# A change to a kernel

A Trainium2 kernel in raw Bass. Each change is traced through the code before it is run; then its result is given, and at the end why.

## The inputs

From the reference program:

~~~python
kernel_name = 'mk_adaln_ffn_d2_seqx_r4_59dd1c'
~~~

The reference program's inputs, by name, type and shape:

~~~text
x: float32 [8, 256, 512]
itok_Bx257_0_4111: int32 [8, 257]
itok_B_37_3939: int32 [8]
itok_B_0_6: int32 [8]
L0_cond_Wq: float32 [512, 512]
L0_cond_Wk: float32 [256, 512]
L0_cond_Wv: float32 [256, 512]
L0_cond_Wo: float32 [512, 512]
L0_cond_q_norm_scale: float32 [64]
L0_cond_k_norm_scale: float32 [64]
L0_cond_k_blocks: float32 [4112, 4, 16, 64]
L0_cond_v_blocks: float32 [4112, 4, 16, 64]
L0_ffn_gate_w: float32 [8, 512]
L0_ffn_W: float32 [512, 512]
L0_ffn_atoms: float32 [64, 4096]
L0_ffn_expert_atom_weights: float32 [8, 64]
L0_ffn_importance: float32 [8, 4096]
L0_ffn_mask_idx: int32 [4096]
L1_cond_W: float32 [512, 512]
L1_cond_A: float32 [8, 16, 512]
L1_cond_Bm: float32 [8, 512, 16]
L1_cond_scalings: float32 [8]
L1_ffn_gate_w: float32 [512, 8]
L1_ffn_fc1_w: float32 [8, 512, 512]
L1_ffn_fc1_b: float32 [8, 512]
L1_ffn_fc2_w: float32 [8, 512, 512]
L1_ffn_fc2_b: float32 [8, 512]
L1_ffn_alpha: float32 [8]
~~~

## The kernel

This version passes the check below. Parts that the changes do not touch are left out, as marked.

~~~python
import itertools
import numpy as np
import concourse.bass as bass
from concourse import mybir
from contextlib import ExitStack
F32 = mybir.dt.float32
BF16 = mybir.dt.bfloat16
I32 = mybir.dt.int32
ALU = mybir.AluOpType
ACT = mybir.ActivationFunctionType
AX = mybir.AxisListType.X
P = 128
NB, T, D = 8, 256, 512
N = NB * T
NT = N // P
KC = D // P
NH, NG, HD = 8, 4, 64
# ... lines 18 to 20 left out
WIN = 256
NJ = 2 * WIN
NC = NJ // P
KW = WIN + P
# ... lines 25 to 29 left out
NE = 8
NS = 4096
ST = NS // P
NTILE = (2 * N + NE * (P - 1)) // P
PAIRS = (NTILE + 1) // 2
FULL = 24
FP, REST = FULL // 2, NTILE - FULL
BOTH, LAST = (0, 1), tuple(range(NTILE - 2 * (PAIRS - 1)))
# ... lines 38 to 41 left out
DX = D + 4
DG = D + NE
RANK = 16
BIG = 1e30
KD = NG * HD
HEADS = (0, 2, 1, 3, 4, 6, 5, 7)
def words(region, off, dims, dt=F32, parts=P):
    n = int(np.prod(dims))
    a = region[0:parts, off:off + n]
    if dt != F32:
        a = a.bitcast(dt)
    if len(dims) == 1:
        return a
    names = "abcd"[:len(dims)]
    return a.rearrange(f"p ({' '.join(names)}) -> p {' '.join(names)}",
                       **{c: int(d) for c, d in zip(names[1:], dims[1:])})
def program(nc, d):
    ctx = ExitStack()
    with ctx:
# ... lines 61 to 67 left out
        R2 = sb("R2", [P, 16384])
        R3 = sb("R3", [P, NT * DX])
        R4 = sb("R4", [P, NT * DX])
        zero = words(R1, 0, [2048])
        wq = words(R1, 2048, [KC, D])
        tabq_a = words(R1, 4096, [NT, HD])
        tabq_b = words(R1, 5120, [NT, HD])
        rq_a = words(R1, 6144, [D])
        rq_b = words(R1, 6656, [D])
        sq_q = [words(R2, 5120 + D // 2 * s, [D // 2], BF16) for s in range(2)]
# ... lines 78 to 80 left out
        table_bc = words(R3, 0, [BLK + NB * NBLK + 24], I32)
        hits = words(R3, 2112, [NC, 3, NB * SW])
        jrow_i = words(R3, 6500, [NJ], I32)
        win = words(R3, 7012, [NB, SB])
        eqk = words(R3, 7276, [NB, 9])
        tmp9 = words(R3, 7348, [NB, 9])
        wr_blk = words(R3, 7420, [NB, SW])
# ... lines 88 to 95 stand in the diff
        tabk_b = words(R2, 6912, [NT, HD])
        imp = words(R2, 5632, [ST, NE])
        wgt = words(R2, 15872, [ST, NE + 1])
        eaw = words(R2, 8480, [P], F32, NE)
        ang = words(R2, 8960, [NT, HD // 2])
        ang2 = words(R2, 9472, [NT, HD // 2])
        xt = [words(region, base, [KC, 4 * P]) for region, base in ((R2, 10752), (R1, 8192), (R1, 10240))]
        kv_out = [words(R2, base, [D]) for base in (12800, 13312, 4096, 4608)]
        rk_a = words(R2, 13824, [KD])
        rk_b = words(R2, 14080, [KD])
        nrm = [words(R2, 14336 + KD * s, [KD]) for s in range(2)]
        sq = [words(R2, base, [KD]) for base in (14848, 15104, 5120, 5376)]
        sin_t = words(R2, 15360, [NT, HD // 2])
        cos_t = words(R2, 15872, [NT, HD // 2])
        k_t = [words(R2, 1024 * s, [2, NJ]) for s in range(2)]
        q_in = words(R2, 2048, [2, D])
        q_t = [words(R2, 3072 + 1024 * s, [4, T]) for s in range(2)]
        msk_s = [words(R2, 12800 + KW * s, [KW]) for s in range(4)]
        prob = [words(R2, 5888 + KW * s, [KW]) for s in range(4)]
        prob_t = [words(R2, base, [4, NJ // P - 1, P]) for base in (7424, 14336)]
        mask = words(R2, 8960, [2, KW])
        beyond = words(R2, 9728, [NJ])
        o_t = [words(R2, base, [KC, P]) for base in (10240, 15872)]
        stage = [words(R2, 10752 + 1024 * s, [1024]) for s in range(2)]
        w_o = words(R4, 0, [KC, DG])
        w0_t = words(R4, KC * DG, [KC, D])
        kv = [words(R4, KC * DG + 2048 + 2048 * s, [NC, D]) for s in range(2)]
        m_w = words(R1, 0, [KC, NE, D])
        a_rows = words(R3, 0, [NT, DX])
        xs_in = [words(R3, base, [DX]) for base in (0, DX, 2056, 2056 + DX)]
        xs_t = [words(R3, 1032 + 512 * s, [KC, P]) for s in range(2)]
        h_t = [words(R3, 2056 + 512 * s, [KC, P]) for s in range(2)]
        y_sb = [words(R3, 3088 + 512 * s, [D]) for s in range(2)]
        fc1_s = [words(R3, 4112 + 2048 * s, [KC, D]) for s in range(2)]
        yb = [words(R4, 512 * s, [D]) for s in range(2)]
        fc1 = words(R2, 0, [KC, NE, D])
        fc2 = words(R1, 0, [KC, NE, D])
        b2_bc = words(R4, 4096, [NE, D])
        x_row = [words(R3, 512 * s, [D]) for s in range(2)]
        y1 = [words(R3, 1024 + 512 * s, [D]) for s in range(2)]
        x1 = [words(R3, 3072 + 512 * s, [D]) for s in range(2)]
        x1_t = [words(R3, 4096 + 512 * s, [KC, P]) for s in range(2)]
        xa_t = [words(R3, 5120 + 128 * s, [P]) for s in range(2)]
        w1_t = words(R3, 5376, [KC, DG])
        lora_a = words(R3, 5376 + KC * DG, [KC, P])
        lora_b = sb("lora_b", [P, DG])
        zrow = sb("zrow", [P, DX])
        end_i = sb("end_i", [P, NE], I32)
        x2_rows = words(R4, 0, [NT, DX])
        ident = sb("ident", [P, P])
# ... lines 146 to 148 left out
        masks = sb("masks", [P, (KW + NJ) // 2])
        band = words(masks, 0, [KW // 2], BF16)
        jrow = words(masks, KW // 2, [NJ // 2], BF16)
        gate0 = sb("gate0", [P, KC, NE])
        gate1 = sb("gate1", [P, KC, NE])
        w1_g = sb("w1_g", [P, KC, NE])
# ... lines 155 to 157 left out
        lo = sb("lo", [P, NB])
# ... lines 159 to 169 left out
        gains = sb("gains", [P, 2, HD])
        inv_f = sb("inv_f", [P, HD // 2])
# ... lines 172 to 234 left out
        ex_r = edge[:].rearrange("p a b c -> p (a b c)")[:, 0:2 * PAIRS]
        row_i = sb("row_i", [P, NTILE], I32)
        tile_io = sb("tile_io", [P, REST])
        rest_c = [words(region, base, [REST, 2 * NE]) for region, base in ((R4, KC * DG + 2048), (R3, 3088))]
        rest_m = [words(region, base, [REST, 2 * NE]) for region, base in ((R4, KC * DG + 2304), (R3, 3344))]
        ps = ctx.enter_context(nc.psum_tensor("ps", [P, 8, 512], F32))
        rows_d = nc.dram_tensor("rows", [ROWS, DX], F32, kind="Internal").ap()
        def bank(b, dims=None):
# ... lines 243 to 246 left out
            a = ps[:, b, 0:n]
            if len(dims) == 1:
                return a
# ... lines 250 to 256 stand in the diff
        S2 = {}
        for name in ("mstage kvd kvc "
                     "l_tx l_xt l_mm l_ye l_st k_in k_tx k_xt k_w k_m1 k_hg k_m2 k_ye k_yb k_st "
                     "c_in c_x1 c_tx c_xt c_xa c_xe c_h c_x2 c_g c_st").split():
            S2[name] = sem2(name)
        S4 = {name: [sem(f"{name}_{i}") for i in range(4)] for name in ("x_in", "p1k", "l_in")}
# ... lines 263 to 265 left out
        USES = {"open": ("p0", "q0"),
                "first": ("q1", "p0", "ct0", "p1", "ct1", "q0", "k0", "k1"),
                "mid": ("a0", "q1", "h0", "p0", "a1", "p1", "h1", "q0", "k0", "k1", "rt"),
                "last": ("a0", "q1", "h0", "a1", "h1", "rt", "a2"),
                "after": ("h2", "rt")}
        NO, NF, NM, NL = (len(USES[k]) for k in ("open", "first", "mid", "last"))
        def uses(B):
            kind = "open" if B < 0 else "first" if B == 0 else "mid" if B < NB - 1 else "last" if B < NB else "after"
            base = 0 if B < 0 else NO if B == 0 else NO + NF + NM * (min(B, NB - 1) - 1) + (NL if B == NB else 0)
            return {x: base + n for n, x in enumerate(USES[kind])}
# ... lines 276 to 279 left out
        def zero_ends(eng, n, experts):
            eng.wait_ge(S["r_end"], n)
            for e in experts:
                end = eng.value_load(end_i[0:1, e:e + 1], min_val=0, max_val=ROWS - P * NE)
                eng.dma_start(rows_d[bass.ds(end, P), :], zrow[:]).then_inc(S["zrows"], 16)
        @block.sync
        def _(sp):
# ... lines 287 to 305 left out
            chunked = "(k p) n -> p k n"
# ... lines 307 to 309 left out
            sp.dma_start(wq, d["wqkv_t"].rearrange(chunked, p=P)[:, :, 0:D]).then_inc(S["w_q"], 16)
# ... lines 311 to 317 left out
            def zero_cells(n):
                sp.dma_start(mb[:, 2048 * n:2048 * (n + 1)], zero).then_inc(S["zdone"], 16)
            for t in range(NT):
                sp.wait_ge(S["p1o"], t + 1)
                sp.dma_start(np_v[:, t, :], kv_out[t % 4]).then_inc(S4["p1k"][t % 4], 16)
                if t == 0:
                    sp.dma_start(gate0[:], d["gate0_t"].rearrange(chunked, p=P)).then_inc(S["raw_dma"], 16)
# ... lines 325 to 334 stand in the diff
                if t == 6:
                    sp.dma_start(mask_bc, d["mask_idx"].partition_broadcast(P)).then_inc(S["mask_d"], 16)
                if t in (8, 10):
                    zero_cells(t // 2 - 4)
            a0, x0, a1 = (d[n].rearrange("(c p a) n -> c p (a n)", c=NB, p=P) for n in ("acc0", "x", "acc1"))
            mst = d["m_buf"][0:CELLS, :].rearrange("(k p r) e -> p k (r e)", k=KC, p=P)
            def fetch_m(m):
# ... lines 342 to 344 left out
            sp.wait_ge(S["s_dot"], 1)
            sp.wait_ge(S["pre_w"], 2)
            for k in range(KC):
                for x in range(2):
                    row = HD * (4 * (k // 2) + 2 * x + k % 2)
                    sp.dma_start(w_o[HD * x:HD * (x + 1), k, 0:D], d["wo_t"][row:row + HD, :]).then_inc(S["att_w"], 16)
            sp.dma_start(w0_t, d["w0_t"].rearrange(chunked, p=P)).then_inc(S["att_w"], 16)
            sp.wait_ge(S["s_pv"], 1)
            for n in range(2, 8):
# ... lines 354 to 359 stand in the diff
                for m in range(4 * b - 18, 4 * b - 16) if b in (5, 6) else (10, 11) if b == 7 else ():
                    sp.wait_ge(S["m_done"], m - 1)
                    fetch_m(m)
# ... lines 363 to 366 left out
                if b in (1, 2):
                    e = 4 * (b - 1)
                    sp.dma_start(xs_end[:, e:e + 4, :], zero[:, 0:DX].unsqueeze(1).broadcast_to([P, 4, DX])).then_inc(S["zdone"], 16)
                if b == 4:
                    sp.wait_ge(S["mscat"], 16 * ST)
# ... lines 372 to 402 left out
            with sp.Fori(0, FP // 2 - 1) as h:
# ... lines 404 to 406 left out
            sp.wait_ge(S["zrows"], 16 * NE)
            with sp.Fori(FP // 2 - 1, PAIRS // 2 - 2) as h:
                rows0(2 * h, 0)
                rows0(2 * h + 1, 2)
            rows0(PAIRS - 4, 0)
            rows0(PAIRS - 3, 2, LAST)
# ... lines 413 to 421 left out
            def x_io(c0, c1):
                with sp.Fori(c0, c1) as i:
# ... lines 424 to 440 left out
            with sp.Fori(0, FP - 1) as i:
                rows1(i)
            sp.wait_ge(S["q_ok"], 2)
            sp.wait_ge(S["zrows"], 32 * NE)
            with sp.Fori(FP - 1, PAIRS - 2) as i:
                rows1(i)
            rows1(PAIRS - 2, LAST)
        @block.gpsimd
        def _(po):
            po.iota(iot[:, 0:32], [[1, 32]], base=0, channel_multiplier=0)
            po.iota(iot[:, 32:33], [[0, 1]], base=0, channel_multiplier=1)
            po.iota(tile_ii, [[1, REST]], base=FULL, channel_multiplier=0)
            po.iota(jrow_i, [[1, NJ]], base=-WIN, channel_multiplier=0)
            po.memset(ident[:], 0.0)
# ... lines 455 to 457 left out
            po.affine_select(out=ident[:], in_=ident[:], compare_op=ALU.not_equal, fill=1.0, base=0,
# ... lines 459 to 467 left out
            po.affine_select(out=tri[:], in_=tri[:], compare_op=ALU.is_gt, fill=0.0, base=0,
                             pattern=[[1, P]], channel_multiplier=-1)
            po.affine_select(out=band[:], in_=band[:], compare_op=ALU.is_gt, fill=1.0, base=0,
                             pattern=[[1, KW]], channel_multiplier=-1)
            po.drain()
            po.affine_select(out=band[:], in_=band[:], compare_op=ALU.is_ge, fill=1.0, base=WIN,
                             pattern=[[-1, KW]], channel_multiplier=1)
            po.drain().then_inc(S["consts"], 1)
            chunked = "(k p) n -> p k n"
# ... lines 477 to 481 left out
            def inverse_roots(src, out, k):
                x, y, t = nw_x[:, 0:k], nw_y[:, 0:k], nw_t[:, 0:k]
                step(po.tensor_scalar(x, src, 1.0 / HD, RMS_EPS, ALU.mult, ALU.add))
# ... lines 485 to 498 left out
            def old_rows(b):
                for c in range(2):
                    col = c * NB + b
                    po.indirect_dma_start(out=kv[b % 2][:, c, :], out_offset=None, in_=d["kv_pool"],
                                          in_offset=bass.IndirectOffsetOnAxis(ap=old_idx[:, col:col + 1], axis=0)
                                          ).then_inc(S2["kvc"][b % 2], 16)
            def new_rows(b):
                po.wait_ge(S["idx_n"], 1 if b < 2 else 2 if b < 5 else 3)
                for c in (2, 3):
                    col = c * NB + b
                    po.indirect_dma_start(out=kv[b % 2][:, c, :], out_offset=None, in_=d["new_kv"],
                                          in_offset=bass.IndirectOffsetOnAxis(ap=new_idx[:, col:col + 1], axis=0)
# ... lines 511 to 515 left out
            def over_rows(b):
                po.wait_ge(S2["kvc"][b % 2], 32 * (b // 2 + 1))
                for c in range(2):
                    col = c * NB + b
                    po.indirect_dma_start(out=kv[b % 2][:, c, :], out_offset=None, in_=d["new_kv"],
                                          in_offset=bass.IndirectOffsetOnAxis(ap=new_idx[:, col:col + 1], axis=0),
# ... lines 522 to 526 left out
            def cells(t):
                if t:
                    po.wait_ge(S["mscat"], 16 * t)
                po.indirect_dma_start(out=d["m_buf"],
                                      out_offset=bass.IndirectOffsetOnAxis(ap=cell_i[:, t:t + 1], axis=0),
                                      in_=tot[:, t, :], in_offset=None, compute_op=ALU.add
                                      ).then_inc(S["mscat"], 16)
# ... lines 534 to 542 left out
            po.wait_ge(S["delta"], 1)
# ... lines 544 to 547 left out
            po.wait_ge(S["cell_ok"], 1)
            po.wait_ge(S["zdone"], 16 * 9)
# ... lines 550 to 575 left out
            po.wait_ge(S["zdone"], 16 * 11)
            for b in (NB - 2, NB - 1):
                po.wait_ge(S["r_slot"], b + 1)
                for t in (2 * b, 2 * b + 1):
                    if t == NT - 1:
                        po.wait_ge(S["e_row"], 2)
# ... lines 582 to 612 left out
        def _(pe):
            def chunks(out, lhs, rhs, first=True, last=True):
                for k in range(KC):
                    m = pe.matmul(out, lhs(k), rhs(k), start=(k == 0 and first), stop=(k == KC - 1 and last))
                return m
            def turn4(out, src):
# ... lines 619 to 625 stand in the diff
                    pe.wait_ge(S4["x_in"][t // 4], 16)
                wait(pe, S["kv_nr"], t - 7)
                chunks(ps[:, t % 8, :], lambda k: xt[t // 4 % 3][:, k, t % 4 * P:(t % 4 + 1) * P], lambda k: wkv[:, k, :]).then_inc(S["kv_mm"], 1)
            bk, bc = S["bk"], S["bc"]
            def turn_k4(out, s, p):
                for c in range(NC):
                    m = pe.transpose(out[:, c * P:(c + 1) * P], kv[s][:, c, p * P:(p + 1) * P], ident[:])
                return m
            def queries(t, b):
                pe.wait_ge(S["xq"], 16 * (t // 2) + 16)
                return chunks(ps[:, b, :], lambda k: xq[:, k, t % 2 * P:(t % 2 + 1) * P], lambda k: wq[:, k, :])
            def project_q(at, t):
                wait(pe, bc, at[f"p{t % 2}"])
                queries(t, 0).then_inc(bk, 1)
            def turn_q(at, t):
                qt = t % 2
                pe.wait_ge(S["q_rp"], t + 1)
                wait(pe, bc, at[f"q{qt}"])
                turn4(ps[:, 0, :], q_in[:, qt, :]).then_inc(bk, 1)
            def turn_k(at, p, s):
                wait(pe, bc, at[f"k{p}"])
                turn_k4(ps[:, 0, :], s, p).then_inc(bk, 1)
            def dots(B, j, s):
                wait(pe, S["s_mx"], 16 * B + 2 * j - 2)
                for u in (2 * j, 2 * j + 1):
                    qt, h = u // NH, HEADS[u % NH]
                    g = h // 2
                    base, p, jj = 64 * (g % 2), g // 2, (g // 2) * 2 + h % 2
                    pe.matmul(ps[:, 2 + u % 4, 0:KW], q_t[s][base:base + 64, jj, qt * P:(qt + 1) * P],
                              k_t[s][base:base + 64, p, qt * P:qt * P + KW], start=True, stop=True).then_inc(S["s_dot"], 1)
            def turn_p(B, u):
                wait(pe, S["s_sc"], 16 * B + u + 1)
                wait(pe, S["s_pe"], 16 * B + u - 1)
                for c in range(3):
                    m = pe.transpose(ps[:, 6 + u % 2, c * P:(c + 1) * P], prob[u % 4][:, c * P:(c + 1) * P], ident[:])
                m.then_inc(S["s_pt"], 1)
            def mix(B, m, s):
# ... lines 663 to 666 left out
                for c in range(3):
                    for x in range(2):
                        g = NG + 2 * (m % 2) + x
                        n = pe.matmul(ps[HD * x:HD * (x + 1), 1, KC // 2 * P * (m % 2):KC // 2 * P * (m % 2 + 1)].rearrange("p (i q) -> p i q", q=P),
                                      kv[s][:, qt + c, g * HD:(g + 1) * HD], prob_t[m % 2][:, x::2, c, :], start=(c == 0), stop=(c == 2))
                n.then_inc(S["s_pv"], 1)
            def half(x, b):
                lo, hi = (0, D // 2) if x[0] == "a" else (D // 2, DG)
                return chunks(ps[:, b, 0:hi - lo], lambda k: o_t[int(x[1]) % 2][:, k, :], lambda k: w_o[:, k, lo:hi])
            def project(at, x, outs):
                wait(pe, S["s_ot"], outs)
                wait(pe, bc, at[x])
                half(x, 0).then_inc(bk, 1)
            at_v = atoms.rearrange("a (p t) -> a t p", t=ST)
            def cell_deltas():
                pe.wait_ge(S["pre_c"], 1)
# ... lines 683 to 686 left out
                        m = pe.matmul(ps[64 * y:64 * y + 64, 6 + y, t * NE:(t + 1) * NE], at_v[64 * y:64 * y + 64, t, :],
                                      eaw_t[64 * y:64 * y + 64, :], start=True, stop=True)
                m.then_inc(S["delta"], 1)
            def cell_sums(at, x):
                pe.wait_ge(S["eqa"], ST // 4)
                pe.wait_ge(bc, at[f"ct{x}"])
                for t in range(ST // 2):
                    m = pe.matmul(ps[:, 0, t * (NE + 1):(t + 1) * (NE + 1)], eq_all[:, ST // 2 * x + t, :], wgt[:, ST // 2 * x + t, :],
                                  start=True, stop=True)
                m.then_inc(bk, 1)
            def count(at, n):
                wait(pe, S["r_sel"], n)
                wait(pe, bc, at["rt"])
                sel = selb16[:].rearrange("p t e -> p (t e)")
                pe.matmul(ps[:, 0, 0:2 * NE], tri[:], sel, start=True, stop=True)
                pe.matmul(ps[:, 0, 2 * NE:4 * NE], ones[:], sel, start=True, stop=True).then_inc(bk, 1)
            def gates0():
                pe.wait_ge(S["pre_c"], 1)
# ... lines 705 to 717 stand in the diff
                    if j == 0 and first:
                        pe.wait_ge(bc, uses(-1)["q0"] + 1)
                        pe.wait_ge(S["o_kc"], 2)
                        pe.wait_ge(S["q_rp"], 2)
                    elif j == 0:
                        pe.wait_ge(bc, uses(B - 1)["k1"] + 1)
                        if B == 1:
                            pe.wait_ge(S["att_w"], 16 * (2 * KC + 1))
                    if j == NH // 2:
                        pe.wait_ge(bc, at["q1"] + 1)
# ... lines 728 to 732 left out
                    if j == 2 and not last:
                        project_q(at, 2 * B + 2)
                    if j == 4 and not last:
                        project_q(at, 2 * B + 3)
                    if j == 4 and last:
                        project(at, "h1", 2 * B)
                    if j == 6 and not last:
# ... lines 740 to 749 stand in the diff
                    for u in (2 * j - 2, 2 * j - 1):
                        if u >= 0 or not first:
                            turn_p(B if u >= 0 else B - 1, u % 16)
                    if j == 1 and not first:
# ... lines 754 to 764 left out
                    if j == 6 and not last:
# ... lines 766 to 769 left out
                    if j == 7 and last:
                        project(at, "a2", 2 * B + 1)
            opening = uses(-1)
            pe.wait_ge(S["w_q"], 16)
            pe.wait_ge(S["kv_nr"], NT - 6)
            pe.wait_ge(S["eaw_ok"], 1)
            pe.transpose(ps[:, 1, 192:192 + NE], eaw, ident[0:NE, 0:NE]).then_inc(S["pre_w"], 1)
# ... lines 777 to 783 stand in the diff
            pe.wait_ge(S2["kvd"][0], 64)
            for p in range(2):
# ... lines 786 to 791 stand in the diff
            mix(NB - 1, 3, 1)
# ... lines 793 to 799 stand in the diff
                pe.wait_ge(load, landed)
                wait(pe, done[s], i)
                turn4(ps[:, s, :], x).then_inc(turned[s], 1)
# ... lines 803 to 806 left out
            def layer0(h, odd, now, after):
                i = 2 * h + odd
                es = [pe.value_load(ex_i[0:1, bass.ds(2 * i + s, 1)], min_val=0, max_val=NE - 1) for s in now]
                for s in now:
                    pe.wait_ge(S2["l_xt"][s], i + 1)
                    wait(pe, S2["l_ye"][s], i)
                    chunks(ps[:, 2 + s, :], lambda k: xs_t[s][:, k, :], lambda k: m_w[:, k, es[s], :]
                           ).then_inc(S2["l_mm"][s], 1)
                    if s in after:
                        turn_x0(i + 1, h + odd, 2 - 2 * odd, s)
            for s in range(2):
                turn_x0(0, 0, 0, s)
            with pe.Fori(0, FP // 2) as h:
                layer0(h, 0, BOTH, BOTH)
                layer0(h, 1, BOTH, BOTH)
            pe.wait_ge(S["q_ok"], 1)
            with pe.Fori(FP // 2, PAIRS // 2 - 1) as h:
                layer0(h, 0, BOTH, BOTH)
# ... lines 825 to 830 stand in the diff
                pe.wait_ge(S2["c_x1"][s], i + 1)
                wait(pe, S2["c_xt"][s], i)
                turn4(ps[:, s, :], x1[s]).then_inc(S2["c_tx"][s], 1)
# ... lines 834 to 839 left out
            def linear(i, first, more):
                for s in range(2):
# ... lines 842 to 845 left out
                    chunks(ps[:, 2 + s, 0:P], lambda k: lora_a[:, k, :], lambda k: x1_t[s][:, k, :]).then_inc(S2["c_xa"][s], 1)
                for s in range(2):
                    wait(pe, S2["c_x2"][s], i)
                    chunks(ps[:, 4 + s, 0:D // 2], lambda k: x1_t[s][:, k, :], lambda k: w1_t[:, k, 0:D // 2], last=False)
# ... lines 850 to 852 left out
                    pe.matmul(ps[:, 4 + s, 0:D // 2], xa_t[s], lora_b[:, 0:D // 2], start=False, stop=True).then_inc(S2["c_h"][s], 1)
                    chunks(ps[:, 6 + s, 0:DG - D // 2], lambda k: x1_t[s][:, k, :], lambda k: w1_t[:, k, D // 2:DG], last=False)
                    pe.matmul(ps[:, 6 + s, 0:DG - D // 2], xa_t[s], lora_b[:, D // 2:DG], start=False, stop=True
# ... lines 856 to 858 left out
            for s in range(2):
                turn_x1(0, s)
            linear(0, True, True)
# ... lines 862 to 871 stand in the diff
            def layer1(i, now, after):
                es = [pe.value_load(ex_i[0:1, bass.ds(2 * i + s, 1)], min_val=0, max_val=NE - 1) for s in now]
                for s in now:
# ... lines 875 to 877 left out
                    for c in range(KC):
                        m = chunks(ps[:, 2 + s, c * P:(c + 1) * P], lambda k: fc1_s[s][:, k, c * P:(c + 1) * P],
# ... lines 880 to 883 left out
                for s in now:
                    pe.wait_ge(S2["k_hg"][s], i + 1)
                    wait(pe, S2["k_yb"][s], i)
                    chunks(ps[:, 6 + s, :], lambda k: h_t[s][:, k, :], lambda k: fc2[:, k, es[s], :]
                           ).then_inc(S2["k_m2"][s], 1)
            for s in range(2):
                turn_x2(0, s)
            with pe.Fori(0, FP) as i:
                layer1(i, BOTH, BOTH)
            pe.wait_ge(S["q_ok"], 2)
            with pe.Fori(FP, PAIRS - 2) as i:
                layer1(i, BOTH, BOTH)
            layer1(PAIRS - 2, BOTH, LAST)
            layer1(PAIRS - 1, LAST, ())
        @block.scalar
        def _(ac):
            chunked = "(k p) n -> p k n"
            ac.dma_start(wkv, d["wqkv_t"].rearrange(chunked, p=P)[:, :, D:2 * D]).then_inc(S["w_kv"], 16)
# ... lines 902 to 913 left out
            def squares(t):
                ac.wait_ge(S["kv_mm"], t + 1)
                wait(ac, S["rst"], 2 * (t // 2) - 2)
                for h in range(NG):
                    c = ac.activation(sq[t % 4][:, h * HD:(h + 1) * HD], ps[:, t % 8, h * HD:(h + 1) * HD], ACT.Square, accum_out=ss[:, t % 4, h:h + 1])
                c.then_inc(S["kv_sq"], 1)
            def scaled(t):
# ... lines 921 to 925 left out
                for h in range(NG):
                    ac.activation(nrm[t % 2][:, h * HD:(h + 1) * HD], ps[:, t % 8, h * HD:(h + 1) * HD], ACT.Copy, scale=rstd[:, t % 4, h:h + 1])
                wait(ac, S4["p1k"][t % 4], 16 * (t // 4))
                ac.activation(kv_out[t % 4][:, KD:D], ps[:, t % 8, KD:D], ACT.Copy).then_inc(S["kv_nr"], 1)
            for t in range(2):
                squares(t)
            for n in range(NT // 2):
# ... lines 933 to 935 left out
                if n == NT // 2 - 1:
                    ac.wait_ge(S["pre_w"], 1)
                    ac.activation(eaw_t[:], ps[:, 1, 192:192 + NE], ACT.Copy).then_inc(S["pre_c"], 1)
                for t in (2 * n, 2 * n + 1):
                    scaled(t)
            bk, bc = S["bk"], S["bc"]
            def copy_bank(b, dst):
                return ac.activation(dst, ps[:, b, :] if len(dst.shape) == 2 else ps[:, b, :].rearrange("p (a b) -> p a b", b=P),
                                     ACT.Copy)
            def out_of(use, dst):
                wait(ac, bk, use + 1)
                copy_bank(0, dst).then_inc(bc, 1)
            def squares_of(t, b):
                wait(ac, S["q_nw"], t // 2)
                for h in range(NH):
                    c = ac.activation(sq_q[t % 2][:, h * HD:(h + 1) * HD], ps[:, b, h * HD:(h + 1) * HD], ACT.Square,
                                      accum_out=ssq[:, t % 2 * NH + h:t % 2 * NH + h + 1])
                c.then_inc(S["q_ss"], 1)
            def squares_q(at, t):
                ac.wait_ge(bk, at[f"p{t % 2}"] + 1)
                squares_of(t, 0)
            def row_low(at, x, t):
                wait(ac, bk, at[x] + 1)
                ac.activation(a_rows[:, t, 0:D // 2], ps[:, 0, 0:D // 2], ACT.Copy).then_inc(bc, 1)
# ... lines 960 to 964 left out
            def evac(B, u):
                wait(ac, S["s_pt"], 16 * B + u + 1)
                wait(ac, S["s_pv"], 4 * B + u // 4 - 1)
                ac.activation(prob_t[u // 4 % 2][:, u % 4].rearrange(flat), ps[:, 6 + u % 2, 0:KW], ACT.Copy).then_inc(S["s_pe"], 1)
# ... lines 969 to 972 left out
            def o_out(B, qt, read):
                wait(ac, bk, read)
                wait(ac, S["s_pv"], 4 * B + 2 * qt + 2)
                copy_bank(1, o_t[qt].rearrange(flat)).then_inc(S["s_ot"], 1)
            def period(B, s, mid, first, last):
                at = uses(B)
                for j in range(NH):
                    if j == 1:
                        q_out(at, 1, s)
                    if j == 2 and not first:
                        o_out(B - 1, 1, uses(B - 1)["h1"] + 1 if B > 1 else 0)
# ... lines 984 to 987 left out
                    if j == 6 and not last:
                        q_out(at, 0, 1 - s)
                    if j == 7 and not last:
                        k_out(at, 1, 1 - s)
                    for u in (2 * j, 2 * j + 1):
                        expo(B, u)
                    if j == 0 and not first:
# ... lines 995 to 1003 stand in the diff
                        squares_q(at, 2 * B + 3)
                    if j == 6 and not last:
                        k_out(at, 0, 1 - s)
# ... lines 1007 to 1009 left out
            opening = uses(-1)
# ... lines 1011 to 1019 left out
            evac(NB - 1, 15)
            o_out(NB - 1, 1, uses(NB - 1)["h1"] + 1)
            ac.wait_ge(S["e_lg"], 1)
# ... lines 1023 to 1028 stand in the diff
            fc1_v = d["fc1"].rearrange("e (k p) n -> p k e n", p=P)
            def load_fc(dst, src, m, pieces, signal):
                k, n = m // pieces, NE // pieces
                e = slice(n * (m % pieces), n * (m % pieces + 1))
                ac.dma_start(dst[:, k, e], src[:, k, e]).then_inc(signal, 16)
            def layer0(i, slots=BOTH):
                for s in slots:
                    ac.wait_ge(S2["l_tx"][s], i + 1)
                    wait(ac, S2["l_mm"][s], i)
# ... lines 1038 to 1054 stand in the diff
                ac.wait_ge(S2["l_st"][s], 16 * ((NTILE + 1 - s) // 2))
            fc2_v = d["fc2"].rearrange("e (k p) n -> p k e n", p=P)
            def turned(i, s):
                ac.wait_ge(S2["c_tx"][s], i + 1)
                wait(ac, S2["c_h"][s], i)
                ac.activation(x1_t[s].rearrange(flat), ps[:, s, :], ACT.Copy).then_inc(S2["c_xt"][s], 1)
            def x2_out(i, s):
                ac.wait_ge(S2["c_h"][s], i + 1)
                ac.activation(x2_rows[:, 2 * i + s, 0:D // 2], ps[:, 4 + s, 0:D // 2], ACT.Copy)
                ac.wait_ge(S2["c_g"][s], i + 1)
                ac.activation(x2_rows[:, 2 * i + s, D // 2:D], ps[:, 6 + s, 0:D // 2], ACT.Copy)
                if s == 0:
                    ac.wait_ge(S["r_sel"], NB + i)
                ac.activation(lg[:, s, :], ps[:, 6 + s, D // 2:DG - D // 2], ACT.Copy).then_inc(S2["c_x2"][s], 1)
# ... lines 1069 to 1081 left out
            for i in range(KC):
                outs(i)
                load_fc(fc2, fc2_v, 2 * i, 2, S["fc2_d"])
                load_fc(fc2, fc2_v, 2 * i + 1, 2, S["fc2_d"])
            with ac.Fori(KC, NT // 2 - 1) as i:
# ... lines 1087 to 1091 left out
            ac.wait_ge(S["b1_p"], 1)
            ac.activation(b1_t.rearrange(flat), ps[:, 4, 0:NE * KC], ACT.Copy)
            ac.drain()
            ac.wait_ge(S["r_ok"], 2)
            ac.wait_ge(S["fc1_d"], 64 * KC)
            def weights(i, s):
                e = ac.value_load(ex_i[0:1, bass.ds(2 * i + s, 1)], min_val=0, max_val=NE - 1)
                wait(ac, S2["k_m1"][s], i)
                ac.activation(fc1_s[s], fc1[:, :, e, :], ACT.Copy).then_inc(S2["k_w"][s], 1)
# ... lines 1101 to 1114 left out
            with ac.Fori(0, FP - 1) as i:
                gelu(i, BOTH, BOTH)
            ac.wait_ge(S["q_ok"], 2)
            with ac.Fori(FP - 1, PAIRS - 2) as i:
                gelu(i, BOTH, BOTH)
            gelu(PAIRS - 2, BOTH, LAST)
            gelu(PAIRS - 1, LAST, ())
        @block.vector
        def _(ve):
            TT, TS, CP = ve.tensor_tensor, ve.tensor_scalar, ve.tensor_copy
# ... lines 1125 to 1136 left out
            TT(ang, pos[:].unsqueeze(2).broadcast_to([P, NT, HD // 2]), inv_f[:].unsqueeze(1).broadcast_to([P, NT, HD // 2]), ALU.mult)
# ... lines 1138 to 1170 left out
            CP(lo[:], ints[:, 8:16])
# ... lines 1172 to 1178 left out
            hh = HD // 2
# ... lines 1180 to 1182 left out
            def tables(w, a, b):
                for h in range(2):
                    TT(a[:, :, h * hh:(h + 1) * hh], cos_t, gains[:, w, h * hh:(h + 1) * hh].unsqueeze(1).broadcast_to([P, NT, hh]), ALU.mult)
                TT(b[:, :, 0:hh], sin_t, gains[:, w, hh:HD].unsqueeze(1).broadcast_to([P, NT, hh]), ALU.mult)
                TT(b[:, :, hh:HD], sin_t, gains[:, w, 0:hh].unsqueeze(1).broadcast_to([P, NT, hh]), ALU.mult)
# ... lines 1188 to 1198 left out
            def index_work():
# ... lines 1200 to 1213 left out
                TS(off[:], lo[:], part[:, 2:3], None, ALU.add)
# ... lines 1215 to 1218 left out
                TT(eqk, iof[:, 0:9].unsqueeze(1).broadcast_to([P, NB, 9]), carry[:].unsqueeze(2).broadcast_to([P, NB, 9]), ALU.is_equal)
# ... lines 1220 to 1226 left out
                TT(wr_tok, iof[:, 0:SW].unsqueeze(1).broadcast_to([P, NB, SW]), first[:].unsqueeze(2).broadcast_to([P, NB, SW]), ALU.add)
# ... lines 1228 to 1235 left out
                TS(wr_tok, iof[:, 0:SW].unsqueeze(1).broadcast_to([P, NB, SW]), float(BLK), float(BLK), ALU.mult, ALU.add)
                ve.drain()
                TT(wr_tok, wr_tok, lo[:].unsqueeze(2).broadcast_to([P, NB, SW]), ALU.subtract)
                TS(ntf[0][:], iof[:, 0:NB], float(T), None, ALU.mult)
                ve.drain()
                TT(wr_tok, wr_tok, ntf[0][:].unsqueeze(2).broadcast_to([P, NB, SW]), ALU.add)
                TT(edge[:, 0], off[:].unsqueeze(2).broadcast_to([P, NB, NB]), lo[:].unsqueeze(1).broadcast_to([P, NB, NB]), ALU.is_ge)
# ... lines 1243 to 1247 left out
                TT(fidx[:, 0:2], fidx[:, 0:2], off[:].unsqueeze(1).broadcast_to([P, 2, NB]), ALU.add)
# ... lines 1249 to 1252 left out
                for b0, b1 in ((0, 2), (2, 5), (5, 8)):
                    nb, bs = b1 - b0, slice(b0, b1)
                    hv = hits[:, :, 0:nb, :]
                    for c in range(NC):
                        TT(hv[:, c], blk[:, c, bs].unsqueeze(2).broadcast_to([P, nb, NB * SW]),
                           wr_blk.rearrange("p b s -> p (b s)").unsqueeze(1).broadcast_to([P, nb, NB * SW]), ALU.is_equal)
                    ve.drain()
                    yield
                    for c in range(NC):
                        TT(hv[:, c], hv[:, c], wr_tok.rearrange("p b s -> p (b s)").unsqueeze(1).broadcast_to([P, nb, NB * SW]), ALU.mult)
# ... lines 1263 to 1276 left out
                    TT(bv, bv, off[:, bs].unsqueeze(1).broadcast_to([P, NC, nb]), ALU.add)
# ... lines 1278 to 1287 left out
            def rope(src, ra, rb_, a, b, heads, t):
                sv = src.rearrange("p (h x d) -> p h x d", x=2, d=hh)
                bv = rb_.rearrange("p (h x d) -> p h x d", x=2, d=hh)
                TT(ra.rearrange("p (h d) -> p h d", d=HD), src.rearrange("p (h d) -> p h d", d=HD),
                   a[:, t, :].unsqueeze(1).broadcast_to([P, heads, HD]), ALU.mult)
                for y in range(2):
                    last = TT(bv[:, :, y], sv[:, :, 1 - y], b[:, t, y * hh:(y + 1) * hh].unsqueeze(1).broadcast_to([P, heads, hh]), ALU.mult)
                return last
# ... lines 1296 to 1303 left out
            def rope_q(t):
                ve.wait_ge(S["q_ss"], t + 1)
                last = rope(ps[:, 2 if t == 1 else 0, :], rq_a, rq_b, tabq_a, tabq_b, NH, t)
                if t != 1:
                    last.then_inc(S["bc"], 1)
                ve.drain()
                if t > 1:
                    ve.wait_ge(S["bk"], uses(t // 2 - 1 - (1 - t % 2))[f"q{t % 2}"] + 1)
                TT(q_in[:, t % 2, :], rq_a, rq_b, ALU.add).then_inc(S["q_rp"], 1)
                ve.drain()
            def sparse_eq(first, last):
                if first == 0:
                    ve.wait_ge(S["mask_d"], 16)
                for c in range(first, last):
                    t = slice(4 * c, 4 * c + 4)
                    TT(eq_all[:, t], mask_bc.rearrange("p (s t) -> p t s", t=ST)[:, t], ms_f[:, t].unsqueeze(2).broadcast_to([P, 4, P]),
                       ALU.is_equal).then_inc(S["eqa"], 1)
            index = index_work()
            next(index)
            def key_roots(n):
# ... lines 1324 to 1331 left out
                step(TS(x, ss[:, r].rearrange(flat), 1.0 / HD, RMS_EPS, ALU.mult, ALU.add))
# ... lines 1333 to 1339 left out
            for n in range(NT // 2):
                if n == NT // 2 - 2:
                    key_roots(NT // 2 - 1)
                for x in range(2):
                    rope_k(2 * n + x)
                if n in (0, 1, 2, 3, 4):
                    next(index)
                if n in (2, 4):
                    next(index)
                if n == 5:
                    tables(0, tabq_a, tabq_b)
            sparse_eq(0, 4)
            def cell_weights():
                ve.wait_ge(S["mark_ok"], 1)
                CP(wgt[:, :, NE], mark_w[:, 0:1].broadcast_to([P, ST]))
                TS(mark_w[:, 1:2], mark_w[:, 0:1], 1.8, None, ALU.mult)
                ve.wait_ge(S["delta"], 1)
                for x in range(2):
                    half = slice(64 * x, 64 * x + 64)
                    TT(wgt[half, :, 0:NE], ps[half, 6 + x, 0:ST * NE].rearrange("p (t e) -> p t e", e=NE), imp[half], ALU.mult)
                ve.drain().then_inc(S["wgt_ok"], 1)
            def take_cells(x):
                ve.wait_ge(S["bk"], uses(0)[f"ct{x}"] + 1)
# ... lines 1363 to 1365 left out
                TS(dup[:, half], sums_v[:, :, NE], mark_w[:, 1:2], None, ALU.is_ge).then_inc(S["bc"], 1)
            def move_cells():
# ... lines 1368 to 1378 left out
                ve.drain().then_inc(S["cell_ok"], 1)
            bk, bc = S["bk"], S["bc"]
# ... lines 1381 to 1385 left out
            def build_mask(qt):
                ve.scalar_tensor_tensor(mask[:, qt, :], beyond[:, qt * P:qt * P + KW], -BIG, band[:], ALU.mult, ALU.min)
                ve.drain()
            def tops(B, j):
# ... lines 1390 to 1392 left out
                wait(ve, S["s_dot"], 16 * B + 2 * j + 2)
# ... lines 1394 to 1397 left out
                for u in (2 * j, 2 * j + 1):
                    ve.tensor_tensor_reduce(out=msk_s[u % 4], in0=ps[:, 2 + u % 4, 0:KW], in1=mask[:, u // NH, :],
# ... lines 1400 to 1408 left out
            def row_high(at, x, t, half):
                wait(ve, bk, at[x] + 1)
                CP(a_rows[:, t, D // 2:D], ps[:, 0, 0:D // 2])
                TS(lg[:, half, :], ps[:, 0, D // 2:DG - D // 2], 50.0, -50.0, ALU.min, ALU.max).then_inc(bc, 1)
            def add_cells():
                for m in range(16):
                    k, r = KC - 1 - m // 4, P * (m % 4)
                    for q in range(2):
# ... lines 1417 to 1422 left out
                        add = TT(m_w[:, k, e, r:r + P], stage[m % 2].rearrange("p (r e) -> p e r", e=NE)[:, e],
                                 w0_t[:, k, r:r + P].unsqueeze(1).broadcast_to([P, 4, P]), ALU.add)
# ... lines 1425 to 1427 left out
            def b3(a):
                return a.unsqueeze(2).broadcast_to([P, 2, NE])
            def rb(a):
                return a.unsqueeze(1).broadcast_to([P, 2, NE])
            def choose(layer):
# ... lines 1433 to 1457 left out
                if layer == 1:
                    TT(t3.rearrange("p c t e -> p (c t) e"), chosen_e[:].rearrange("p c t e -> p (c t) e"),
                       alpha_bc[:].unsqueeze(1).broadcast_to([P, 4, NE]), ALU.mult)
# ... lines 1461 to 1463 left out
            def place(rows, t, layer, pre, tot_b, done):
# ... lines 1465 to 1478 left out
                TT(t3, chosen_e[:], t1[:].unsqueeze(1).broadcast_to([P, 2, 2, NE]), ALU.mult)
# ... lines 1480 to 1492 left out
            def place0(at, t):
                wait(ve, bk, at["rt"] + 1)
                ve.memset(junk[:, 3:4], 0.0)
                return place(a_rows, t, 0, ps[:, 0, 0:2 * NE], ps[:, 0, 2 * NE:4 * NE], (bc, 1))
            def ends():
                ve.drain()
                CP(end_i[:], run[:])
                ve.drain().then_inc(S["r_end"], 1)
# ... lines 1501 to 1560 left out
            def period(B, s, mid, first, last):
                at = uses(B)
                for j in range(NH):
# ... lines 1564 to 1601 left out
                    if j == 7 and last:
                        wait(ve, bk, at["a2"] + 1)
                        CP(a_rows[:, 2 * B, 0:D // 2], ps[:, 0, 0:D // 2]).then_inc(bc, 1)
# ... lines 1605 to 1638 left out
            ve.wait_ge(S["e_in"], 1)
            TS(lg[:, 1, :], ps[:, 2, D // 2:DG - D // 2], 50.0, -50.0, ALU.min, ALU.max).then_inc(S["e_lg"], 1)
# ... lines 1641 to 1827 left out
~~~

## The check

Each version is built for the chip and then run in the instruction-level simulator with its race detector on. The run must end, and the outputs must be finite and agree with the reference within bounds. A version can fail by a data race, a semaphore race, a deadlock, NaN or inf, wrong values, a read of memory that it has not written, or a refusal by the build. The simulator fills memory that was never written with NaN and refuses most reads of bytes that still belong to an earlier tile.

## Change 1, to the kernel above

~~~diff
--- before.py
+++ after.py
@@ -88,8 +88,8 @@
         wr_tok = words(R3, 7556, [NB, SW])
         tile_ii = words(R3, 7700, [REST], I32)
         raw_wo = words(R4, 0, [KC, D])
-        raw_w1 = words(R4, 2048, [KC, D])
-        raw_b = words(R3, 7740, [KC, P])
+        raw_w1 = [words(R2, base, [KC // 2, D]) for base in (0, 3072)]
+        raw_b = words(R2, 2048, [KC, P])
         atoms = words(R4, KC * DG + 4096, [NS // 2])
         wkv = words(R2, 0, [KC, D])
         tabk_a = words(R2, 5888, [NT, HD])
@@ -250,7 +250,7 @@
             return a.rearrange("p (a b) -> p a b", b=int(dims[-1]))
         S = {}
         for name in ("rope_d gain_d p0_dma table_d imp_d mask_d atoms_d w_kv w_q raw_dma consts zero_ok rope_in rope_r idx_ok idx_n eaw_in imp_s eaw_ok mark_in mark_ok "
-                     "delta wgt_ok eqa cell_ok pre_w pre_c b1_p zdone r_end zrows mscat bk bc e_in e_lg e_row "
+                     "delta wgt_ok eqa cell_ok pre_w pre_c raw1 gates_w b1_p zdone r_end zrows mscat bk bc e_in e_lg e_row "
                      "s_dot s_mx s_exp s_sc s_pt s_pe s_pv s_ot m_done att_w kv_mm kv_sq kv_nr rst rst_l step p1r p1o o_p1 o_k o_kc q_ss q_nw q_rp xq "
                      "r_sel r_slot r_ok q_ok l_f l_ex l_mt k_mt r_l r_lexp acc_z xs_sc x2_sc w5 w1_ok b1_d b2_d fc1_d fc2_d c_rt c_rtc").split():
             S[name] = sem(name)
@@ -325,10 +325,6 @@
                     sp.dma_start(gate1[:], d["gate1"].rearrange(chunked, p=P)).then_inc(S["raw_dma"], 16)
                 if t == 1:
                     sp.dma_start(raw_wo, d["wo"].rearrange(chunked, p=P)).then_inc(S["raw_dma"], 16)
-                if t == 2:
-                    sp.dma_start(raw_w1, d["w1"].rearrange(chunked, p=P)).then_inc(S["raw_dma"], 16)
-                if t == 3:
-                    sp.dma_start(raw_b, d["b_o"].rearrange(chunked, p=P)).then_inc(S["raw_dma"], 16)
                 if t in (4, 5):
                     x = t - 4
                     sp.dma_start(atoms[64 * x:64 * x + 64, :], d["atoms"][:, NS // 2 * x:NS // 2 * (x + 1)]).then_inc(S["atoms_d"], 16)
@@ -354,6 +350,12 @@
                 zero_cells(n)
             sp.dma_start(d["m_buf"][CELLS:CELLS + P, :], zero[:, 0:NE]).then_inc(S["zdone"], 16)
             for b in range(NB):
+                if b == NB - 1:
+                    sp.wait_ge(S["s_dot"], 16 * b)
+                    sp.wait_ge(S["bc"], uses(b - 1)["k1"] + 1)
+                    for x in range(2):
+                        sp.dma_start(raw_w1[x], d["w1"].rearrange(chunked, p=P)[:, KC // 2 * x:KC // 2 * (x + 1)]).then_inc(S["raw1"], 16)
+                    sp.dma_start(raw_b, d["b_o"].rearrange(chunked, p=P)).then_inc(S["raw1"], 16)
                 if b + 2 < NB:
                     sp.wait_ge(S["bk"], uses(b)["p1"] + 1)
                     load_q(b + 2)
@@ -619,7 +621,13 @@
                 for k in range(KC):
                     m = pe.transpose(out[:, k * P:(k + 1) * P], src[:, k * P:(k + 1) * P], ident[:])
                 return m
+            def idle(n, b, lo=0):
+                blocks = 4 - lo // P
+                for _ in range(n):
+                    pe.matmul(ps[:, b, lo:].rearrange("p (a b) -> p a b", b=P), ident[:],
+                              ident[:].unsqueeze(1).broadcast_to([P, blocks, P]), start=True, stop=True)
             pe.wait_ge(S["consts"], 1)
+            idle(6, 7)
             pe.wait_ge(S["w_kv"], 16)
             for t in range(NT):
                 if t % 4 == 0:
@@ -705,13 +713,17 @@
                 for k in range(KC):
                     for x in range(2):
                         col = HD * (4 * (k // 2) + 2 * x + k % 2)
-                        chunks(ps[HD * x:HD * (x + 1), 1, k * NE:(k + 1) * NE], lambda o: raw_wo[:, o, col:col + HD],
-                               lambda o: gate0[:, o, :])
-            def gates1():
-                for k in range(KC):
-                    chunks(ps[:, 1, 64 + k * NE:64 + (k + 1) * NE], lambda o: raw_w1[:, o, k * P:(k + 1) * P],
-                           lambda o: gate1[:, o, :])
-                chunks(ps[:, 1, 128:128 + NE], lambda o: raw_b[:, o, :], lambda o: gate1[:, o, :]).then_inc(S["pre_w"], 1)
+                        m = chunks(ps[HD * x:HD * (x + 1), 1, k * NE:(k + 1) * NE], lambda o: raw_wo[:, o, col:col + HD],
+                                   lambda o: gate0[:, o, :])
+                m.then_inc(S["pre_w"], 1)
+            def gate_w1(k):
+                if k == 0:
+                    pe.wait_ge(S["raw1"], 16 * 3)
+                chunks(ps[:, 6, KW + k * NE:KW + (k + 1) * NE], lambda o: raw_w1[o // 2][:, o % 2, k * P:(k + 1) * P],
+                       lambda o: gate1[:, o, :])
+            def gate_b():
+                chunks(ps[:, 6, KW + KC * NE:KW + (KC + 1) * NE], lambda o: raw_b[:, o, :], lambda o: gate1[:, o, :]
+                       ).then_inc(S["gates_w"], 1)
             def period(B, s, mid, first, last):
                 at = uses(B)
                 for j in range(NH):
@@ -740,10 +752,12 @@
                         turn_q(at, 2 * B + 2)
                     if j == 7 and not last:
                         turn_k(at, 1, 1 - s)
+                    if j in (3, 6) and last:
+                        gate_w1(j // 3 - 1)
                     if j == 7 and last:
+                        gate_w1(2)
                         count(at, B)
                     if j == 1 and first:
-                        gates1()
                         pe.wait_ge(S["wgt_ok"], 1)
                     if j == 3 and first:
                         pe.wait_ge(S["pre_c"], 2)
@@ -777,7 +791,7 @@
             project_q(opening, 0)
             pe.wait_ge(S["kv_nr"], NT - 5)
             queries(1, 2).then_inc(S["o_p1"], 1)
-            pe.wait_ge(S["raw_dma"], 16 * 5)
+            pe.wait_ge(S["raw_dma"], 16 * 3)
             gates0()
             cell_deltas()
             turn_q(opening, 0)
@@ -786,6 +800,7 @@
                 turn_k4(ps[:, 3 + p, :], 0, p).then_inc(S["o_k"], 1)
             periods(pe, period)
             at = uses(NB)
+            gate_w1(3)
             for u in (14, 15):
                 turn_p(NB - 1, u)
             project(at, "h2", 2 * NB - 1)
@@ -793,7 +808,9 @@
             pe.wait_ge(S["s_ot"], 2 * NB)
             half("h1", 2).then_inc(S["e_in"], 1)
             half("a1", 3).then_inc(S["e_in"], 1)
+            gate_b()
             count(at, NB)
+            idle(15, 7)
             pe.wait_ge(S["r_ok"], 1)
             pe.wait_ge(S["m_done"], 16)
             def turn_x(x, load, landed, done, turned, i, s):
@@ -825,6 +842,7 @@
                 layer0(h, 1, BOTH, BOTH)
             layer0(PAIRS // 2 - 1, 0, BOTH, LAST)
             layer0(PAIRS // 2 - 1, 1, LAST, ())
+            idle(9, 7)
             pe.wait_ge(S["w5"], 48)
             pe.wait_ge(S["w1_ok"], 1)
             def turn_x1(i, s):
@@ -862,10 +880,12 @@
             with pe.Fori(1, NT // 2 - 1) as i:
                 linear(i, False, True)
             linear(NT // 2 - 1, False, False)
+            idle(3, 1)
             count1(NT // 2, False)
             pe.wait_ge(S["b1_d"], 16)
             pe.wait_ge(S2["c_x2"][0], NT // 2)
             pe.transpose(ps[:, 4, 0:NE * KC], b1_rows, ident[0:NE * KC, 0:NE * KC]).then_inc(S["b1_p"], 1)
+            idle(14, 1)
             pe.wait_ge(S["r_ok"], 2)
             pe.wait_ge(S["fc1_d"], 64 * KC)
             pe.wait_ge(S["fc2_d"], 32 * KC)
@@ -995,9 +1015,8 @@
                         row_low(at, "a0", 2 * B - 2)
                     if j == 1 and first:
                         ac.wait_ge(S["pre_w"], 2)
-                        ac.activation(w_o[:, :, D:DG], ps[:, 1, 0:KC * NE].rearrange("p (a b) -> p a b", b=NE), ACT.Copy)
-                        ac.activation(w1_g[:].rearrange("p a b -> p (a b)"), ps[:, 1, 64:64 + KC * NE], ACT.Copy)
-                        ac.activation(lora_b[:, D:DG], ps[:, 1, 128:128 + NE], ACT.Copy).then_inc(S["pre_c"], 1)
+                        ac.activation(w_o[:, :, D:DG], ps[:, 1, 0:KC * NE].rearrange("p (a b) -> p a b", b=NE), ACT.Copy
+                                      ).then_inc(S["pre_c"], 1)
                     if j == 2 and not last:
                         squares_q(at, 2 * B + 2)
                     if j == 4 and not last:
@@ -1023,6 +1042,9 @@
             ac.activation(a_rows[:, NT - 1, D // 2:D], ps[:, 2, 0:D // 2], ACT.Copy).then_inc(S["e_row"], 1)
             ac.wait_ge(S["e_in"], 2)
             ac.activation(a_rows[:, NT - 1, 0:D // 2], ps[:, 3, 0:D // 2], ACT.Copy).then_inc(S["e_row"], 1)
+            ac.wait_ge(S["gates_w"], 1)
+            ac.activation(w1_g[:].rearrange("p a b -> p (a b)"), ps[:, 6, KW:KW + KC * NE], ACT.Copy)
+            ac.activation(lora_b[:, D:DG], ps[:, 6, KW + KC * NE:KW + (KC + 1) * NE], ACT.Copy)
             ac.wait_ge(S["xs_sc"], 32 * NT)
             ac.wait_ge(S["m_done"], 16)
             ac.wait_ge(S["r_ok"], 1)
@@ -1038,17 +1060,19 @@
                     ac.activation(xs_t[s].rearrange(flat), ps[:, s, :], ACT.Copy).then_inc(S2["l_xt"][s], 1)
                 ac.wait_ge(S["l_f"], i + 1)
                 ac.activation(ew[:], ew_in[:], ACT.Exp).then_inc(S["l_ex"], 1)
-            for i in range(4 * KC):
+            for i in range(4 * KC + 2):
                 layer0(i)
-                load_fc(fc1, fc1_v, i, 4, S["fc1_d"])
+                if i < 4 * KC:
+                    load_fc(fc1, fc1_v, i, 4, S["fc1_d"])
                 if i == 1:
                     zero_ends(ac, 1, range(NE // 2, NE))
-                if i == 3 * KC:
+                if i == 4 * KC:
                     ac.activation(w1_t[:, :, D:DG], w1_g[:], ACT.Copy).then_inc(S["w1_ok"], 1)
                     ac.dma_start(w1_t[:, :, 0:D], d["w1_t"].rearrange(chunked, p=P)).then_inc(S["w5"], 16)
+                if i == 4 * KC + 1:
                     ac.dma_start(lora_a, d["a_t"].rearrange(chunked, p=P)).then_inc(S["w5"], 16)
                     ac.dma_start(lora_b[:, 0:D], d["b_t"]).then_inc(S["w5"], 16)
-            with ac.Fori(4 * KC, PAIRS - 1) as i:
+            with ac.Fori(4 * KC + 2, PAIRS - 1) as i:
                 layer0(i)
             layer0(PAIRS - 1, LAST)
             for s in range(2):
~~~

### Trace

1. Hunks in order.
 - Layout: `raw_w1` becomes two [2,512] pieces at R2 0 and 3072. `raw_b` moves to R2 2048.
 - Semaphores: `raw1` and `gates_w` are new.
 - SP: the raw_w1/raw_b loads at t==2,3 go. Three loads on `raw1` appear at b==7.
 - PE: `idle` is defined and `idle(6,7)` added. `gates0` now increments `pre_w`. `gates1` is replaced by `gate_w1(0..3)` and `gate_b` in bank 6, columns 384 to 423. The `raw_dma` wait falls from 80 to 48. `idle` is added on bank 7 and bank 1.
 - ACT: the period-0 copies of w1_g and lora_b move to after `gates_w`. The fc1 loop runs to 18 trips, with the w1_t and lora loads at i=16 and 17. The Fori starts at 18.

2. Does SP overwrite live R2 words? raw_w1[0] is words 0..1023, which is `k_t[0]`. raw_w1[1] is 3072..4095, which is `q_t[0]`. raw_b is 2048..2559, which is `q_in[:, 0]`. Period B uses slot B%2, so period 6 is the last reader of slot 0. `sp.wait_ge(S["s_dot"], 16 * b)` is 112, all dots of periods 0 to 6. Period 7 uses slot 1, and its copies into slot 1-s are guarded by `not last`. The last `q_in` slot-0 read is `turn_q` of t=14, use `q0` of period 6. The wait on `uses(6)["k1"]+1` comes later in the USES order. The R2 placement closes.

3. Who overwrites raw_w1 later? `fc1` covers all of R2, loaded by ACT after `ac.wait_ge(S["gates_w"], 1)`. That increment sits on the last matmul of `gate_b`, and the Trainium skill's TensorE page says matmuls complete in program order. All four `gate_w1` calls precede it, so this closes. `raw1` gets exactly 48 from three DMAs, and PE waits for 48, so every byte has landed.

4. `raw_dma`: gate0, gate1 and raw_wo give 3*16=48, matching the new wait. `pre_w` gets 1 from the eaw transpose and 1 from `gates0`. SP's w_o loads and ACT's w_o copy wait for 2, so raw_wo has been read. w0_t at R4 2080 no longer meets raw_w1. `pre_c` still reaches 2 before PE's j==3 wait. These counts close.

5. Does the new SP wait at b==7 hold back something period 6 needs? The loads after it include `fetch_m(10)` and `fetch_m(11)`. Whether the vector engine needs m=10 in period 6 stands in left-out lines, so no cycle is shown.

6. `idle(6,7)`: the operands are `ident`, complete after `consts`. The output is 4*128=512 fp32, one bank. The next use of bank 7 is t=7 on the same engine, which is in order. Legal and ordered.

7. Now `gate_w1` in bank 6. It writes columns 384..415. `turn_p` puts even u into the same bank, columns 0..383, and ACT drains it with `ps[:, 6 + u % 2, 0:KW]`, incrementing `s_pe`. The bytes are disjoint, but the Trainium skill's PSUM page says two engines on one bank and quadrant collide even at disjoint columns, so the guard must go by bank. Both accesses span all 128 partitions. Is each `gate_w1` ordered after the pending `evac`?

8. Period 7, j=3. At j=2 PE issued `turn_p` for u=2 (bank 6) and u=3 (bank 7). turn_p(3) waits `s_pe` for 16B+2, meaning evac 0 and 1 are done. It does not require evac(2), which reads bank 6. At j=3 `gate_w1(0)` stands before this trip's turn_p(4). Only turn_p(4) waits for 16B+3, the count that covers evac(2). The gate itself waits only on `raw1`, a DMA count. Dots wait on `s_mx`, a vector-engine count that does not include evac(2). A wait among the left-out lines ahead of the gate cannot be excluded.

9. j=6: the previous bank-6 transpose is u=8 at j=5, and turn_p(9) needs only evac 0..7. The gate again precedes turn_p(10), the first printed wait that covers evac(8). `mix` has its wait left out; mix(1) consumes u=4..7 and has no data need for u=8. j=7: the previous transpose is u=10, and `gate_w1(2)` stands before both `count` and turn_p(12). After the periods, `gate_w1(3)` stands before turn_p(14), with evac(12) the pending one. `project(at, "a2", 2 * B + 1)` waits on `s_ot`, whose place after evac(12) is not printed. So four places share one pattern: the write comes just ahead of the wait that would protect its bank.

10. Does the surrounding code order bank sharing at disjoint columns? The vector engine reads bank 2 columns 256..263 and increments `e_lg`. ACT waits for that before reading columns 0..255. Those two reads share no bytes, so bank ordering is a live concern here. Whether the detector reports the step 8 pair depends on its bank test. By timing, dots 6 and 7 run between turn_p(3) and the gate, so evac(2) may well have finished. No printed semaphore says so.

11. `gate_b` follows `s_ot` >= 16, after ACT's evac(15), so bank 6 is quiet. `idle(15,7)` also follows it. ACT reads bank 6 after `gates_w` while PE writes bank 7. PE next writes bank 6 in `linear`, after `w1_ok`, which ACT raises after those copies. `idle(9,7)` touches no bank named in layer0's printed lines. `idle(3,1)` and `idle(14,1)` come after the last x1 turn has been copied. The bank of `count1` is left out, so it stays open.

12. ACT's loop: NTILE = (4096+1016)//128 = 39 and PAIRS = 20. Static trips 0..17, Fori 18 to 19, then layer0(19) give 20 trips in all. The fc1 pieces remain 16, so `fc1_d` reaches 256. `w5` still gets 48. w1_g is written before the i=16 copy reads it, and ACT's waits on `l_mm` in between cover that write, since PE raises `l_mm` behind its wait on ACT's later `l_xt`. Closes.

13. Weighing: layout, counts and loop bounds hold. The exposed access is `gate_w1` in bank 6 against ACT's `evac` of the preceding even u, with no printed wait ordering them at j=3 or j=6. The values themselves should be right. The likelier outcome is a report of a PSUM bank conflict, with a pass possible if a left-out wait orders them.

Verdict before the run: it fails with a data race (chance of passing: 43 in 100).

### Result

The version failed with a data race.

~~~text
PsumBankConflict: PSUM bank conflict (core 0): Activation READ(ps) and the earlier PE WRITE(ps) both use PSUM bank 6, partitions 0-31, and nothing orders them: the earlier instruction is PE instruction #1147 and engine Activation is only synchronized with PE instructions through #1138.
Prior Instruction I-3909 :  PE Matmult out=[dt.float32@ps_set+3456:[[4096, 128], [1, 8]]] in=[dt.float32@gate1_set+24:[[32, 128], [1, 8]], dt.float32@R2_set+3584:[[16384, 128], [1, 128]]] start_tensor_calc=False stop_tensor_calc=True tile_size=(128, 128) tile_position=(0, 0) 
Current Instruction I-6577 : ACT Activation wait:S[s_pv]>=27 out=[dt.float32@R2_set+8192:[[16384, 128], [1, 384]]] in=[dt.float32@ps_set+3072:[[4096, 128], [1, 384]], 0, 1, 0] func=ActivationFunctionType.Copy  update:S[s_pe]++1
~~~

## Trying a fix

Step 8 found it: PE write ps+3456 is `gate_w1(0)`, and the Activation read of ps+3072 is period 7's `evac` of u=2, synchronized only through #1138. Each of step 9's places also needs its own `s_pe` count; at j=7 `count` goes first, keeping its old order before that wait.

~~~diff
--- before.py
+++ after.py
@@ -718,4 +718,5 @@
                 m.then_inc(S["pre_w"], 1)
             def gate_w1(k):
+                pe.wait_ge(S["s_pe"], 16 * (NB - 1) + (3, 9, 11, 13)[k])
                 if k == 0:
                     pe.wait_ge(S["raw1"], 16 * 3)
@@ -756,6 +757,6 @@
                         gate_w1(j // 3 - 1)
                     if j == 7 and last:
+                        count(at, B)
                         gate_w1(2)
-                        count(at, B)
                     if j == 1 and first:
                         pe.wait_ge(S["wgt_ok"], 1)
~~~

Counts 115, 121, 123 and 125 cover the bank 6 reads of u=2, 8, 10 and 12. Each is the count that the next `turn_p` waits for anyway, so a new deadlock is unlikely, and `s_pt` orders every later read after the gate. The remaining risk is a fault that this one hid, chiefly `idle` on bank 1 around the left-out `count1`, whose bank is not printed. Chance of passing: 80 in 100.

The patched version passed the check.

The run confirms that the four `s_pe` counts, with `count` moved ahead of `gate_w1(2)`, leave no reported conflict; the patched version was not run on a chip. It cures the fault and leaves `gate_w1` at the four places that the change chose, three in the last period and one after it, except that `gate_w1(2)` now follows `count`. Issuing them after `pe.wait_ge(S["s_ot"], 2 * NB)` would also order them. The waits at j=6, at j=7 and after the periods, and the swap, were not tested alone.

## Why change 1 failed

The deciding rule is in the Trainium skill's PSUM page: keep two engines apart by bank and quadrant, disjoint columns or not. Before the change, `turn_p` made the only printed PE writes to bank 6 in the periods, each after the first behind its own `s_pe` wait. On a chip, overlapping accesses raise PSUM_COLLISION and the reads mostly return wrong data. An overlap on a chip was not run.

The trace in hindsight. The forecast before the change's run was right, and step 8 decided it.

Step 10's "may well have finished" was a timing guess that ordered nothing. Its doubt about the detector's bank test is settled: disjoint columns still conflict.

Steps 8 and 9 rested partly on left-out waits. The message rules out a saving wait for j=3; the other three places were never run to a report. The patched version's pass settles step 5's possible cycle and step 11's open `count1` bank for the simulator: the run ended, and with the `idle` calls unchanged it brought no report.

To carry over. When small matmuls are tucked into spare columns of a PSUM bank that another engine drains, check each of that engine's accesses to the same bank and quadrants against the new write. A read of earlier data needs a wait that covers it before the write, because a wait placed after the write does not order the two; a later read must come behind a wait that covers the write.
